# A change to a kernel

A Trainium2 kernel in Tile for eight cores. Each change is traced through the code before it is run; then its result is given, and at the end why.

## The inputs

From the reference program:

~~~python
kernel_name = 'mk_prb_d2_jaxref_r8_cb4391'
~~~

The reference program's inputs, by name, type and shape, before any split over the cores:

~~~text
L0_attn_x: bfloat16 [2, 1024, 128]
L0_attn_ln_w: bfloat16 [128]
L0_attn_ln_b: bfloat16 [128]
L0_attn_qkv_w: bfloat16 [384, 128]
L0_attn_qkv_b: bfloat16 [384]
L0_attn_out_w: bfloat16 [128, 128]
L0_attn_out_b: bfloat16 [128]
L0_ffn_gate_w: bfloat16 [128, 64]
L0_ffn_gate_b: bfloat16 [64]
L0_ffn_w1: bfloat16 [64, 128, 512]
L0_ffn_b1: bfloat16 [64, 512]
L0_ffn_w2: bfloat16 [64, 512, 128]
L0_ffn_b2: bfloat16 [64, 128]
L1_attn_W_rvk: bfloat16 [384, 128]
L1_attn_W_out: bfloat16 [128, 128]
L1_attn_time_decay: bfloat16 [128]
L1_attn_time_first: bfloat16 [128]
L1_ffn_Wg: bfloat16 [128, 8]
L1_ffn_W1: bfloat16 [8, 128, 256]
L1_ffn_b1: bfloat16 [8, 256]
L1_ffn_W2: bfloat16 [8, 256, 128]
L1_ffn_b2: bfloat16 [8, 128]
~~~

## The kernel

This version passes the check below.

~~~python
import numpy as np
import ml_dtypes
import concourse.bass as bass
from concourse import mybir
F32 = mybir.dt.float32
BF = mybir.dt.bfloat16
I32 = mybir.dt.int32
AF = mybir.ActivationFunctionType
OP = mybir.AluOpType
AX = mybir.AxisListType
GROUPS = [list(range(8))]
LN2 = 0.6931471805599453
def input_shard_spec():
    e8 = ("core_a", "core_b", "hbm")
    return {
        "L0_ffn_w1": (e8, None, None),
        "L0_ffn_b1": (e8, None),
        "L0_ffn_w2": (e8, None, None),
        "L0_ffn_b2": (e8, None),
    }
def _consts():
    r = np.arange(128)
    ident = np.eye(128)
    us = (r[:, None] < r[None, :]).astype(np.float32)
    ones = np.ones((128, 128))
    blk8 = (r[:, None] // 8 == r[None, :] // 8).astype(np.float32)
    iota_c = np.ascontiguousarray(np.broadcast_to((np.arange(512) // 8 - 128)[None, :], (128, 512))).astype(ml_dtypes.bfloat16)
    cb = np.concatenate([ident, blk8, us, ones], axis=1).astype(ml_dtypes.bfloat16)
    wt = np.zeros((2, 16, 8, 16, 8), np.float32)
    for b in range(2):
        for s0 in range(16):
            for s1 in range(16):
                if (s0 // 2) ^ (4 * b) < (s1 // 2) ^ (4 * b):
                    for e in range(8):
                        wt[b, s0, e, s1, e] = 1
    wt = wt.reshape(256, 128).astype(ml_dtypes.bfloat16)
    cf = np.zeros((128, 20 + 256), np.float32)
    for s in range(4):
        cf[:, s] = 16 * s + r // 8 - 128
    for e in range(8):
        cf[:, 4 + e] = r % 8 == e
    for v in range(8):
        cf[:, 12 + v] = (r // 8) % 8 == v
    cf[:, 20:] = np.arange(256)[None, :]
    c8 = np.zeros((128, 512 + 1024), np.float32)
    for e in range(8):
        c8[e, 0:512] = np.arange(512) % 8 == e
        c8[e, 512:] = np.arange(1024) // 128 == e
    c8 = c8.astype(ml_dtypes.bfloat16)
    ct = np.zeros((8, 16), np.float32)
    for me in range(8):
        for q in range(8):
            if q // 4 == me // 4 and q < me:
                ct[me, q] = (me - 1 - q) * 256
            else:
                ct[me, 8 + q] = -1.0e30
    return cb, cf, c8, ct, iota_c, wt
def kernel(tc, ins, outs):
    nc = tc.nc
    out = outs[0].rearrange("b n d -> (b n) d")
    xf = ins["L0_attn_x"].rearrange("b n d -> (b n) d")
    V, S, G, T = nc.vector, nc.scalar, nc.gpsimd, nc.tensor
    cb_np, cf_np, c8_np, ct_np, io_np, wt_np = _consts()
    d_cb = nc.inline_tensor(cb_np, "k_cb")
    scr = nc.dram_tensor("k_scr", [128, 2048], BF)
    d_cf = nc.inline_tensor(cf_np, "k_cf")
    d_c8 = nc.inline_tensor(c8_np, "k_c8")
    d_ct = nc.inline_tensor(ct_np, "k_ct")
    d_io = nc.inline_tensor(io_np, "k_io")
    d_wt = nc.inline_tensor(wt_np, "k_wt")
    with tc.sbuf_pool(name="sb", bufs=1) as sb, \
            tc.sbuf_pool(name="wk", bufs=2) as wk, \
            tc.sbuf_pool(name="ep", bufs=3) as ep, \
            tc.psum_pool(name="pS", bufs=2) as pS, \
            tc.psum_pool(name="pO", bufs=1) as pO, \
            tc.psum_pool(name="pM", bufs=3) as pM:
        def st(shape, dt, name):
            return sb.tile(shape, dt, name=name)
        def ps1(shape=(128, 512), dt=F32):
            return pM.tile(list(shape), dt, name="m", tag="m")
        cols = [0.0]
        def MM(o, lhsT, rhs, **kw):
            n = 1
            for d in rhs.shape[1:]:
                n *= d
            cols[0] += n * lhsT.shape[0] / 128.0
            T.matmul(o, lhsT=lhsT, rhs=rhs, **kw)
        def ps2():
            return pS.tile([128, 1024], F32, name="S", tag="S")
        pid = nc.sync.partition_id()
        bat = pid // 4
        xs = st([128, 18, 128], BF, "xs")
        cb = st([128, 512], BF, "cb")
        S.dma_start(out=cb[:], in_=d_cb[:, :])
        qw = st([128, 3, 128], BF, "qw")
        S.dma_start(out=qw[:], in_=ins["L0_attn_qkv_w"].rearrange("(a p) d -> p a d", p=128))
        nc.sync.dma_start(out=xs[:, 0:8, :].rearrange("p (a j) d -> p a (j d)", j=2),
                          in_=xf[bass.ds(bat * 1024, 1024), :].rearrange("(a p j) d -> p a (j d)", p=128, j=2))
        nc.sync.dma_start(out=xs[:, 8:10, :], in_=xf[bass.ds(pid * 256, 256), :].rearrange("(p h) d -> p h d", h=2))
        nc.sync.dma_start(out=xs[:, 10:18, :].rearrange("p (a j) d -> p a (j d)", j=2),
                          in_=xf[bass.ds((1 - bat) * 1024, 1024), :].rearrange("(a p j) d -> p a (j d)", p=128, j=2))
        qbr = st([128, 384], BF, "qbr")
        V.memset(qbr[:], 0.0)
        S.dma_start(out=qbr[0:1, :], in_=ins["L0_attn_qkv_b"][:].unsqueeze(0))
        S.preload_act_table_set("natural_log_exp_and_others")
        lnw = st([128, 2], BF, "lnw")
        gw = st([128, 72], BF, "gw")
        qb = st([128, 1], BF, "qb")
        gbb = st([128, 72], BF, "gbb")
        cf = st([128, 276], F32, "cf")
        with nc.allow_non_contiguous_dma(reason="small parameter vectors"):
            G.dma_start(out=lnw[:, 0:1], in_=ins["L0_attn_ln_w"][:].unsqueeze(1))
            G.dma_start(out=lnw[:, 1:2], in_=ins["L0_attn_ln_b"][:].unsqueeze(1))
            G.dma_start(out=gw[:, 0:64], in_=ins["L0_ffn_gate_w"][:, :])
            G.dma_start(out=cf[:], in_=d_cf[:, :])
            nc.sync.dma_start(out=gw[:, 64:72], in_=ins["L0_ffn_gate_w"][:, bass.ds(pid * 8, 8)])
            nc.sync.dma_start(out=gbb[:, 64:72], in_=ins["L0_ffn_gate_b"][bass.ds(pid * 8, 8)].unsqueeze(0).to_broadcast([128, 8]))
            G.dma_start(out=gbb[:, 0:64], in_=ins["L0_ffn_gate_b"][:].unsqueeze(0).to_broadcast([128, 64]))
            G.dma_start(out=qb[:], in_=ins["L0_attn_qkv_b"][256:384].unsqueeze(1))
        wt = st([128, 128], BF, "wt")
        nc.sync.dma_start(out=wt[:], in_=d_wt[bass.ds(bat * 128, 128), :])
        iota_c = st([128, 512], BF, "iota_c")
        nc.sync.dma_start(out=iota_c[:], in_=d_io[:, :])
        c8 = st([128, 1536], BF, "c8")
        nc.sync.dma_start(out=c8[:], in_=d_c8[:, :])
        w1 = st([128, 8, 512], BF, "w1")
        nc.sync.dma_start(out=w1[:], in_=ins["L0_ffn_w1"].rearrange("e d h -> d e h"))
        w2 = st([128, 8, 4, 128], BF, "w2")
        nc.sync.dma_start(out=w2[:].rearrange("p e t d -> p e (t d)"),
                          in_=ins["L0_ffn_w2"].rearrange("e (p t) d -> p e (t d)", p=128))
        b1 = st([128, 512], BF, "b1")
        b2 = st([128, 128], BF, "b2")
        ow = st([128, 128], BF, "ow")
        nc.sync.dma_start(out=ow[:], in_=ins["L0_attn_out_w"][:, :])
        obb = st([128, 128], BF, "obb")
        nc.sync.dma_start(out=obb[:], in_=ins["L0_attn_out_b"][:].unsqueeze(0).to_broadcast([128, 128]))
        rw = st([128, 3, 128], BF, "rw")
        nc.sync.dma_start(out=rw[:], in_=ins["L1_attn_W_rvk"].rearrange("(a p) d -> p a d", p=128))
        row = st([128, 128], BF, "row")
        nc.sync.dma_start(out=row[:], in_=ins["L1_attn_W_out"][:, :])
        tdf = st([128, 2], BF, "tdf")
        with nc.allow_non_contiguous_dma(reason="small parameter vectors"):
            nc.sync.dma_start(out=tdf[:, 0:1], in_=ins["L1_attn_time_decay"][:].unsqueeze(1))
            nc.sync.dma_start(out=tdf[:, 1:2], in_=ins["L1_attn_time_first"][:].unsqueeze(1))
        wg = st([128, 8], BF, "wg")
        nc.sync.dma_start(out=wg[:], in_=ins["L1_ffn_Wg"][:, :])
        m1 = st([128, 8, 256], BF, "m1")
        nc.sync.dma_start(out=m1[:], in_=ins["L1_ffn_W1"].rearrange("e d h -> d e h"))
        m2 = st([128, 8, 2, 128], BF, "m2")
        nc.sync.dma_start(out=m2[:].rearrange("p e t d -> p e (t d)"),
                          in_=ins["L1_ffn_W2"].rearrange("e (p t) d -> p e (t d)", p=128))
        mb1 = st([128, 256], BF, "mb1")
        mb2 = st([128, 1024], BF, "mb2")
        ct = st([128, 16], F32, "ct")
        nc.sync.dma_start(out=ct[:], in_=d_ct[bass.ds(pid, 1), :].to_broadcast([128, 16]))
        ident = cb[:, 0:128]
        blk8 = cb[:, 128:256]
        us = cb[:, 256:384]
        ones = cb[:, 384:512]
        ind_e = c8[:, 0:512]
        sel8 = c8[:, 512:1536]
        epsc = st([128, 4], F32, "epsc")
        G.memset(epsc[:, 0:1], 1e-5)
        G.memset(epsc[:, 1:2], 1e-10)
        G.memset(epsc[:, 2:3], 8 * LN2)
        G.memset(epsc[:, 3:4], 1.0)
        zw = st([128, 1], BF, "zw")
        V.memset(zw[:], 0.0)
        def keep(o):
            MM(o[:, 0:256], lhsT=zw[:, 0:1].to_broadcast([128, 128]), rhs=ident[:, 0:1].to_broadcast([128, 256]), start=False, stop=False, skip_group_check=True)
        v32 = st([128, 8, 16, 32], BF, "v32")
        V.memset(v32[:], 0.0)
        V.memset(v32[:, :, :, 8:9], 1.0)
        def warm(n):
            t = ps1()
            for _ in range(n):
                T.matmul(t[:], lhsT=zw[:, 0:1].to_broadcast([128, 128]), rhs=zw[:, 0:1].to_broadcast([128, 512]), start=True, stop=True, skip_group_check=True)
        def stats(x_ap, n, name):
            s6 = st([128, n, 6], F32, name + "6")
            for i in range(n):
                V.bn_stats(s6[:, i, :], x_ap[:, i, :])
            mean = st([128, n], F32, name + "m")
            dm = st([128, n], F32, name + "d")
            v = st([128, n], F32, name + "v")
            V.tensor_tensor(dm[:], s6[:, :, 1], s6[:, :, 4], op=OP.subtract)
            V.tensor_tensor(mean[:], s6[:, :, 1], s6[:, :, 4], op=OP.add)
            V.tensor_tensor(v[:], s6[:, :, 2], s6[:, :, 5], op=OP.add)
            V.scalar_tensor_tensor(dm[:], dm[:], 32.0, dm[:], op0=OP.mult, op1=OP.mult)
            V.tensor_tensor(v[:], v[:], dm[:], op=OP.add)
            V.tensor_scalar(mean[:], mean[:], 0.5, None, op0=OP.mult)
            return mean, v
        def rstd(v, n, name, scale=1.0 / 128, eps=0):
            t = st([128, n], F32, name + "l")
            r = st([128, n], F32, name + "r")
            S.activation(t[:], v[:], AF.Ln, bias=epsc[:, eps:eps + 1], scale=scale)
            S.activation(r[:], t[:], AF.Exp, scale=-0.5)
            return r
        man = tc.manual_schedule(engines={mybir.EngineType.PE, mybir.EngineType.Activation, mybir.EngineType.DVE})
        man.__enter__()
        warm(5)
        pw = ps1([128, 1024], BF)
        for a in range(3):
            T.transpose(pw[:, a * 128:(a + 1) * 128], qw[:, a, :], ident)
        wqT = st([128, 3, 128], BF, "wqT")
        S.copy(wqT[:].rearrange("p a b -> p (a b)"), pw[:, 0:384])
        lnwf = st([128, 2], F32, "lnwf")
        V.tensor_copy(lnwf[:], lnw[:])
        slot = list(range(8)) + list(range(10, 18))
        xT = st([128, 16, 128], BF, "xT")
        s6a = st([128, 10, 6], F32, "s6a")
        am = st([128, 10], F32, "am")
        av = st([128, 10], F32, "av")
        ad = st([128, 10], F32, "ad")
        al = st([128, 10], F32, "al")
        ar = st([128, 10], F32, "ar")
        r1 = st([128, 10], F32, "r1")
        def bn10(lo, hi):
            for i in range(lo, hi):
                V.bn_stats(s6a[:, i, :], xs[:, (i + 8) % 10, :])
        def stats10(lo, hi):
            z = slice(lo, hi)
            V.tensor_tensor(ad[:, z], s6a[:, z, 1], s6a[:, z, 4], op=OP.subtract)
            V.tensor_tensor(av[:, z], s6a[:, z, 2], s6a[:, z, 5], op=OP.add)
            V.scalar_tensor_tensor(ad[:, z], ad[:, z], 32.0, ad[:, z], op0=OP.mult, op1=OP.mult)
            V.tensor_tensor(av[:, z], av[:, z], ad[:, z], op=OP.add)
            V.tensor_tensor(am[:, z], s6a[:, z, 1], s6a[:, z, 4], op=OP.add)
            V.tensor_scalar(am[:, z], am[:, z], 0.5, None, op0=OP.mult)
        def rs10(lo, hi):
            z = slice(lo, hi)
            S.activation(al[:, z], av[:, z], AF.Ln, bias=epsc[:, 1:2], scale=(1 + 1e-5) / 128)
            S.activation(ar[:, z], al[:, z], AF.Exp, scale=-0.5)
        s6b = st([128, 8, 6], F32, "s6b")
        sm2 = st([128, 8], F32, "sm2")
        sv2 = st([128, 8], F32, "sv2")
        sd2 = st([128, 8], F32, "sd2")
        rl = st([128, 8], F32, "rl")
        r1b = st([128, 8], F32, "r1b")
        def bn8(lo, hi):
            for i in range(lo, hi):
                V.bn_stats(s6b[:, i, :], xs[:, 10 + i, :])
        def stats8():
            V.tensor_tensor(sd2[:], s6b[:, :, 1], s6b[:, :, 4], op=OP.subtract)
            V.tensor_tensor(sv2[:], s6b[:, :, 2], s6b[:, :, 5], op=OP.add)
            V.scalar_tensor_tensor(sd2[:], sd2[:], 32.0, sd2[:], op0=OP.mult, op1=OP.mult)
            V.tensor_tensor(sv2[:], sv2[:], sd2[:], op=OP.add)
            V.tensor_tensor(sm2[:], s6b[:, :, 1], s6b[:, :, 4], op=OP.add)
            V.tensor_scalar(sm2[:], sm2[:], 0.5, None, op0=OP.mult)
        xn2 = st([128, 10, 128], BF, "xn2")
        hT = st([128, 1280], BF, "hT")
        def h_t(lo, n, act):
            pt = pO.tile([128, 1024], BF, name="hq", tag="O") if n == 2 and lo >= 6 else ps1([128, 1024], BF)
            for i in range(n):
                T.transpose(pt[:, i * 128:(i + 1) * 128], xn2[:, lo + i, :], ident)
            if act:
                S.activation(hT[:, lo * 128:(lo + n) * 128], pt[:, 0:n * 128], AF.Identity, bias=lnwf[:, 1:2], scale=lnwf[:, 0:1])
            else:
                V.tensor_scalar(hT[:, lo * 128:(lo + n) * 128], pt[:, 0:n * 128], lnwf[:, 0:1], lnwf[:, 1:2], op0=OP.mult, op1=OP.add)
        def qk_bias(w, n, two):
            if two:
                t = ps2()
                u, ss = t[:, 0:n], t[:, 512:512 + n]
            elif n == 256:
                t = ps1()
                u, ss = t[:, 0:n], t[:, 256:256 + n]
            else:
                u, ss = ps1()[:], ps1()[:]
            T.matmul(u, lhsT=qbr[:, w * 128:(w + 1) * 128], rhs=ones[:, 0:1].to_broadcast([128, n]), start=True, stop=False)
            return u, ss
        def qk_norm(dst, w, src, n, name, uss):
            u, ss = uss
            T.matmul(u, lhsT=wqT[:, w, :], rhs=src, start=False, stop=True)
            yield
            sq = st([128, n], BF, name + "sq")
            S.activation(sq[:], u, AF.Square)
            yield
            T.matmul(ss, lhsT=blk8, rhs=sq[:], start=True, stop=True)
            lg = st([128, n], F32, name + "lg")
            S.activation(lg[:], ss, AF.Ln, scale=65536.0)
            rn = st([128, n], F32, name + "rn")
            S.activation(rn[:], lg[:], AF.Exp, scale=-0.5, bias=epsc[:, 2:3])
            V.scalar_tensor_tensor(dst, rn[:], 1e12, u, op0=OP.min, op1=OP.mult)
            yield
        qT = st([128, 256], BF, "qT")
        kT = st([128, 1024], BF, "kT")
        qm = st([128, 2, 8, 128], BF, "qm")
        lgt = st([128, 16, 72], F32, "lgt")
        t8 = st([128, 16, 8], F32, "t8")
        lps = {}
        def logits(i0):
            pl = lps[i0] = ps1()
            for i in range(4):
                MM(pl[:, i * 72:(i + 1) * 72], lhsT=xT[:, i0 + i, :], rhs=gch[:], start=True, stop=False)
                MM(pl[:, i * 72:(i + 1) * 72], lhsT=xT[:, i0 + i, :], rhs=gcl[:], start=False, stop=True)
        def lgraw(i0):
            S.copy(lgt[:, i0:i0 + 4, :].rearrange("p i e -> p (i e)"), lps[i0][:, 0:288])
        def r_all():
            S.activation(al[:], av[:], AF.Ln, bias=epsc[:, 0:1], scale=1.0 / 128)
            S.activation(r1[:], al[:], AF.Exp, scale=-0.5)
        def x_mm(k):
            pt = ps1([128, 1024], BF)
            for i in range(8):
                T.transpose(pt[:, i * 128:(i + 1) * 128], xs[:, slot[8 * k + i], :], ident)
            return pt
        def x_cp(pt, k, q, n):
            S.copy(xT[:, 8 * k + q:8 * k + q + n, :].rearrange("p a b -> p (a b)"), pt[:, q * 128:(q + n) * 128])
        def v_proj(k):
            pv = ps1()
            for i in range(4):
                T.matmul(pv[:, i * 128:(i + 1) * 128], lhsT=hT[:, (4 * k + i) * 128:(4 * k + i + 1) * 128], rhs=wqT[:, 2, :], start=True, stop=True)
            V.tensor_copy(v32[:, 4 * k:4 * k + 4, :, 0:8], pv[:].rearrange("p (i h d) -> p i h d", i=4, d=8))
        fz = [pO.tile([128, 512], F32, name="fz", tag="O")]
        def fill(n):
            for _ in range(n):
                T.matmul(fz[0][:, 0:128], lhsT=zw[:, 0:1].to_broadcast([128, 128]), rhs=zw[:, 0:1].to_broadcast([128, 128]), start=True, stop=True, skip_group_check=True)
        fill(3)
        p0 = x_mm(0)
        x_cp(p0, 0, 0, 8)
        bn10(0, 4)
        stats10(0, 4)
        rs10(0, 4)
        bq = qk_bias(0, 256, True)
        bk = qk_bias(1, 256, True)
        pg = ps1()
        T.matmul(pg[:, 0:72], lhsT=ones, rhs=gw[:], start=True, stop=True)
        gc = st([128, 72], F32, "gc")
        gch = st([128, 72], BF, "gch")
        gcl = st([128, 72], BF, "gcl")
        def xn2_v(p):
            i = (p + 8) % 10
            V.tensor_scalar(xn2[:, i, :], xs[:, i, :], am[:, p:p + 1], ar[:, p:p + 1], op0=OP.subtract, op1=OP.mult)
        V.scalar_tensor_tensor(gc[:], pg[:, 0:72], -1.0 / 128, gw[:], op0=OP.mult, op1=OP.add)
        V.tensor_copy(gch[:], gc[:])
        V.tensor_tensor(gcl[:], gc[:], gch[:], op=OP.subtract)
        bn10(4, 6)
        for p in range(4):
            xn2_v(p)
        p1 = x_mm(1)
        x_cp(p1, 1, 0, 4)
        fill(3)
        logits(0)
        fill(2)
        h_t(8, 2, True)
        bn10(6, 8)
        h_t(0, 2, False)
        lgraw(0)
        x_cp(p1, 1, 4, 4)
        fz[0] = pO.tile([128, 512], F32, name="fz", tag="O")
        fill(2)
        gq = qk_norm(qT[:], 0, hT[:, 1024:1280], 256, "q", bq)
        gk = qk_norm(kT[:, 0:256], 1, hT[:, 0:256], 256, "k0", bk)
        next(gq)
        next(gk)
        next(gq)
        next(gk)
        bn10(8, 10)
        stats10(4, 10)
        logits(4)
        logits(8)
        fill(3)
        bn8(0, 2)
        rs10(4, 10)
        lgraw(4)
        for p in range(4, 8):
            xn2_v(p)
        next(gq)
        for v in range(4):
            V.tensor_scalar(qm[:, :, v, :], qT[:].rearrange("p (h t) -> p h t", h=2), cf[:, 12 + v:13 + v], 0.0, op0=OP.mult, op1=OP.add)
        for v in range(4, 8):
            G.tensor_scalar(qm[:, :, v, :], qT[:].rearrange("p (h t) -> p h t", h=2), cf[:, 12 + v:13 + v], 0.0, op0=OP.mult, op1=OP.add)
        next(gk)
        h_t(2, 4, False)
        kb = qk_bias(1, 512, False)
        lgraw(8)
        r_all()
        bn8(2, 4)
        fill(4)
        def second_keys():
            g = qk_norm(kT[:, 256:768], 1, hT[:, 256:768], 512, "k1", kb)
            next(g)
            next(g)
            for p in (8, 9):
                xn2_v(p)
            h_t(6, 2, False)
            v_proj(0)
            bn8(4, 8)
            yield
            stats8()
            next(g)
            yield
            v_proj(1)
            logits(12)
            S.activation(rl[:], sv2[:], AF.Ln, bias=epsc[:, 0:1], scale=1.0 / 128)
            S.activation(r1b[:], rl[:], AF.Exp, scale=-0.5)
            route_a()
            yield
            lgraw(12)
            g = qk_norm(kT[:, 768:1024], 1, hT[:, 768:1024], 256, "k2", qk_bias(1, 256, False))
            next(g)
            next(g)
            route_b()
            yield
            next(steps)
            next(g)
            for i in range(16):
                G.tensor_scalar(xn[:, i, :], xs[:, slot[i], :], sr[:, i:i + 1], nmr[:, i:i + 1], op0=OP.mult, op1=OP.add)
            S.activation(wd[:], tdf[:, 0:1], AF.Exp)
            G.tensor_scalar(wd[:], wd[:], -1.0, 0.0, op0=OP.mult, op1=OP.add)
            G.tensor_copy(uf[:], tdf[:, 1:2])
            yield
        sr = st([128, 16], F32, "sr")
        nmr = st([128, 16], F32, "nmr")
        xn = st([128, 16, 128], BF, "xn")
        gbf = st([128, 72], F32, "gbf")
        wT = st([128, 5, 128], BF, "wT")
        owT, roT = wT[:, 0, :], wT[:, 4, :]
        obF = st([128, 128], F32, "obF")
        base = st([128, 2, 128], F32, "base")
        wd = st([128, 1], F32, "wd")
        uf = st([128, 1], F32, "uf")
        tw = st([128, 256], F32, "tw")
        wB = st([128, 256], F32, "wB")
        def scale_max(E, i0, r_):
            E.tensor_tensor(lgt[:, i0:i0 + 8, :], lgt[:, i0:i0 + 8, :], r_.unsqueeze(2).to_broadcast([128, 8, 72]), op=OP.mult)
            E.tensor_tensor(lgt[:, i0:i0 + 8, :], lgt[:, i0:i0 + 8, :], gbf[:].unsqueeze(1).to_broadcast([128, 8, 72]), op=OP.add)
            for i in range(i0, i0 + 8):
                V.max(t8[:, i, :], lgt[:, i, 0:64])
        def route_a():
            G.tensor_copy(gbf[:], gbb[:])
            G.tensor_copy(sr[:, 0:8], r1[:, 2:10])
            scale_max(G, 0, sr[:, 0:8])
        def route_b():
            G.tensor_copy(sr[:, 8:16], r1b[:])
            scale_max(V, 8, r1b[:])
            G.tensor_tensor(nmr[:, 0:8], am[:, 2:10], r1[:, 2:10], op=OP.mult)
            G.tensor_tensor(nmr[:, 8:16], sm2[:], r1b[:], op=OP.mult)
            for z in (slice(0, 8), slice(8, 16)):
                G.tensor_scalar(nmr[:, z], nmr[:, z], -1.0, 0.0, op0=OP.mult, op1=OP.add)
            G.memset(b1[:], 0.0)
            nc.sync.dma_start(out=b1[0:8, :], in_=ins["L0_ffn_b1"][:, :])
            G.memset(b2[:], 0.0)
            nc.sync.dma_start(out=b2[0:8, :], in_=ins["L0_ffn_b2"][:, :])
            G.memset(mb1[:], 0.0)
            nc.sync.dma_start(out=mb1[0:8, :], in_=ins["L1_ffn_b1"][:, :])
            G.memset(mb2[:], 0.0)
            nc.sync.dma_start(out=mb2[0:1, :], in_=ins["L1_ffn_b2"].rearrange("e d -> (e d)").unsqueeze(0))
        def consts2():
            pw2 = ps1([128, 1024], BF)
            T.transpose(pw2[:, 0:128], ow[:], ident)
            for a in range(3):
                T.transpose(pw2[:, (1 + a) * 128:(2 + a) * 128], rw[:, a, :], ident)
            T.transpose(pw2[:, 512:640], row[:], ident)
            V.tensor_copy(wT[:].rearrange("p a b -> p (a b)"), pw2[:, 0:640])
            yield
            po = ps1()
            T.matmul(po[:, 0:128], lhsT=qb[:, 0:1].to_broadcast([128, 128]), rhs=owT, start=True, stop=True)
            V.tensor_tensor(obF[:], po[:, 0:128], obb[:], op=OP.add)
            for h in range(2):
                V.tensor_scalar(base[:, h, :], xs[:, 8 + h, :], am[:, h:h + 1], r1[:, h:h + 1], op0=OP.subtract, op1=OP.mult)
            V.tensor_tensor(base[:], base[:], xs[:, 8:10, :], op=OP.add)
            V.tensor_tensor(base[:], base[:], obF[:].unsqueeze(1).to_broadcast([128, 2, 128]), op=OP.add)
            V.tensor_scalar(tw[:], cf[:, 20:276], wd[:, 0:1], None, op0=OP.mult)
            V.tensor_scalar(wB[:], cf[:, 20:276], 0.0, wd[:, 0:1], op0=OP.mult, op1=OP.add)
        rcv = st([128, 8, 256], BF, "rcv")
        def moe():
            mk = st([128, 16, 8], BF, "mk")
            V.tensor_tensor(mk[:], lgt[:, :, 64:72], t8[:, :, 2:3].to_broadcast([128, 16, 8]), op=OP.is_ge)
            eg = st([128, 16, 11], F32, "eg")
            G.tensor_tensor(eg[:, :, 0:8], lgt[:, :, 64:72], t8[:, :, 0:1].to_broadcast([128, 16, 8]), op=OP.subtract)
            G.tensor_tensor(eg[:, :, 8:11], t8[:, :, 0:3], t8[:, :, 0:1].to_broadcast([128, 16, 3]), op=OP.subtract)
            yield 0
            mkp = mk[:].rearrange("p (k j) e -> p k j e", j=2)
            pt_ = ps1()
            MM(pt_[:, 0:128], lhsT=mk[:].rearrange("p i e -> p (i e)"), rhs=ones, start=True, stop=True)
            totB = st([128, 128], BF, "totB")
            V.tensor_copy(totB[:], pt_[:, 0:128])
            pp = ps1()
            pp4 = pp[:, 0:128].rearrange("p (k j e) -> p k j e", j=2, e=8)
            for j in range(2):
                MM(pp4, lhsT=us, rhs=mkp[:, :, j:j + 1, :].to_broadcast([128, 8, 2, 8]), start=(j == 0), stop=False, skip_group_check=True)
            MM(pp4[:, :, 1, :], lhsT=ident, rhs=mkp[:, :, 0, :], start=False, stop=False, skip_group_check=True)
            yield 0
            MM(pp[:, 0:128], lhsT=totB[:], rhs=wt[:], start=False, stop=True, skip_group_check=True)
            posm = st([128, 2, 8, 8], BF, "posm")
            for j in range(2):
                V.scalar_tensor_tensor(posm[:, j, :, :], mkp[:, :, j, :], -128.0, pp4[:, :, j, :], op0=OP.mult, op1=OP.add)
            P = st([128, 2, 8, 64, 8], BF, "P")
            it3 = iota_c[:].rearrange("p (c e) -> p c e", e=8)
            def pbuild(eng, j, k0, n):
                eng.tensor_tensor(P[:, j, k0:k0 + n, :, :], posm[:, j, k0:k0 + n, :].unsqueeze(2).to_broadcast([128, n, 64, 8]),
                                  it3.unsqueeze(1).to_broadcast([128, n, 64, 8]), op=OP.is_equal)
            for k0 in range(2):
                for j in range(2):
                    pbuild(V, j, k0, 1)
            posx = st([128, 2, 8, 8], BF, "posx")
            for j in range(2):
                V.scalar_tensor_tensor(posx[:, j, :, :].rearrange("p e k -> p k e"), mkp[:, :, j, :], -128.0, pp4[:, :, j, :], op0=OP.mult, op1=OP.add)
            def spread():
                ppt = ps1([128, 1024], BF)
                for j in range(2):
                    T.transpose(ppt[0:64, j * 128:(j + 1) * 128], posx[:, j, :, :].rearrange("p e k -> p (e k)"), ident)
                posT = st([64, 128, 2], BF, "posT")
                V.tensor_copy(posT[:].rearrange("q p j -> q j p"), ppt[0:64, 0:256].rearrange("q (j p) -> q j p", j=2))
                nc.sync.dma_start(out=scr[:, :].rearrange("(c e) (k t) -> (e k) c t", e=8, k=8),
                                  in_=posT[:].rearrange("q p j -> q (p j)").unsqueeze(1).to_broadcast([64, 16, 256]))
                for hb in range(2):
                    src0 = bat * 4 if hb == 0 else (1 - bat) * 4
                    nc.sync.dma_start(out=PB[:, 4 * hb:4 * hb + 4, :].rearrange("p k t -> p (k t)"), in_=scr[:, bass.ds(src0 * 256, 1024)])
                for j in range(2):
                    pbuild(V, j, 5, 3)
            PB = st([128, 8, 256], BF, "PB")
            yield 0
            c2 = consts2()
            pb = ps1()
            order = [(k, j) for k in range(8) for j in range(2)]
            for i, (k, j) in enumerate(order):
                MM(pb[:], lhsT=xn[:, 2 * k + j, :], rhs=P[:, j, k, :, :].rearrange("p c e -> p (c e)"), start=(i == 0), stop=(i == 15))
                if i == 7:
                    S.activation(eg[:], eg[:], AF.Exp)
                    gd = st([128, 16], F32, "gd")
                    V.tensor_reduce(gd[:], eg[:, :, 8:11], axis=AX.X, op=OP.add)
                    gdr = st([128, 16], F32, "gdr")
                    V.reciprocal(gdr[:], gd[:])
                    gt = st([128, 16, 8], BF, "gt")
                    G.tensor_tensor(eg[:, :, 0:8], eg[:, :, 0:8], gdr[:].unsqueeze(2).to_broadcast([128, 16, 8]), op=OP.mult)
                    G.tensor_tensor(gt[:], eg[:, :, 0:8], mk[:], op=OP.mult)
                if i == 1:
                    for b in range(2):
                        pbuild(V, b, 2, 3)
                if i == 3:
                    spread()
                if i in (9, 11, 13):
                    next(c2, None)
                if i % 2 == 1:
                    yield 0
            bufT = st([128, 64, 8], BF, "bufT")
            V.tensor_copy(bufT[:].rearrange("p c e -> p (c e)"), pb[:])
            PT = st([128, 4, 2048], BF, "PT")
            for s in range(4):
                V.tensor_scalar(PT[:, s, :], PB[:].rearrange("p k t -> p (k t)"), cf[:, s:s + 1], None, op0=OP.is_equal)
            yield 0
            hTs = st([128, 4, 64, 8], BF, "hTs")
            phs = []
            def ffn1(ht):
                ph = ps1()
                MM(ph[:], lhsT=b1[:, ht::4], rhs=ind_e, start=True, stop=False, skip_group_check=True)
                for e in range(8):
                    MM(ph[:, e::8], lhsT=w1[:, e, ht::4], rhs=bufT[:, :, e], start=False, stop=(e == 7), skip_group_check=True)
                phs.append(ph)
            def gelu(ht):
                S.activation(hTs[:, ht, :, :].rearrange("p c e -> p (c e)"), phs[ht][:], AF.Gelu)
            for ht in range(3):
                ffn1(ht)
                yield 0
            for ht in range(3):
                gelu(ht)
            pgs = ps2()
            for s in range(4):
                for i, (k, j) in enumerate(order):
                    MM(pgs[:, s * 8:(s + 1) * 8], lhsT=P[:, j, k, s * 16:(s + 1) * 16, :].rearrange("p c e -> p (c e)"),
                             rhs=gt[:, 2 * k + j, :], start=(i == 0), stop=(i == 15))
            gsm = st([128, 4, 8], F32, "gsm")
            V.tensor_tensor(gsm[:], pgs[:, 0:32].rearrange("p (s e) -> p s e", e=8), cf[:, 4:12].unsqueeze(1).to_broadcast([128, 4, 8]), op=OP.mult)
            gsl = st([128, 4], F32, "gsl")
            V.tensor_reduce(gsl[:], gsm[:], axis=AX.X, op=OP.add)
            ffn1(3)
            gelu(3)
            S.preload_act_table_set("natural_log_exp_and_others")
            for _ in range(2):
                keep(obuf[max(obuf)])
            py = ps1()
            MM(py[:], lhsT=b2[:], rhs=ind_e, start=True, stop=False, skip_group_check=True)
            for ht in range(4):
                for e in range(8):
                    MM(py[:, e::8], lhsT=w2[:, e, ht, :], rhs=hTs[:, ht, :, e], start=False, stop=(e == 7 and ht == 3), skip_group_check=True)
            yT = st([128, 512], BF, "yT")
            V.tensor_copy(yT[:], py[:])
            yield 0
            pyt = ps1([128, 1024], BF)
            for s in range(4):
                T.transpose(pyt[:, s * 128:(s + 1) * 128], yT[:, s * 128:(s + 1) * 128], ident)
            y = st([128, 4, 128], BF, "y")
            for s in range(4):
                V.tensor_scalar(y[:, s, :], pyt[:, s * 128:(s + 1) * 128], gsl[:, s:s + 1], None, op0=OP.mult)
            yield 0
            snd = st([128, 8, 256], BF, "snd")
            for k in range(4):
                pc = ps1()
                for i in range(4):
                    ti = 4 * k + i
                    for s in range(4):
                        MM(pc[:, i * 128:(i + 1) * 128], lhsT=PT[:, s, (ti // 2) * 256 + ti % 2:(ti // 2) * 256 + 256:2],
                                 rhs=y[:, s, :], start=(s == 0), stop=(s == 3))
                    if i % 2 == 1:
                        yield 0
                V.tensor_copy(snd[:, 2 * k:2 * k + 2, :].rearrange("p c f -> p (c f)"), pc[:])
            with tc.collective(replica_groups=GROUPS, shared_outs=[rcv[:]], sems=1) as cc:
                (sem,) = cc.sems
                n = cc.remote_dma_broadcast_einops(rcv[:], snd[:], remote_sem=sem, rearrange="R p S f -> S p R f")
                cc.wait_inc(sem, n, acquire=[rcv[:]])
        Pf = st([128, 257], F32, "Pf")
        Af = st([128, 257], F32, "Af")
        Bf = st([128, 257], F32, "Bf")
        G.memset(Pf[:, 0:1], -1.0e38)
        G.memset(Af[:, 0:1], 0.0)
        G.memset(Bf[:, 0:1], 0.0)
        M0 = st([128, 256], F32, "M0")
        N0 = st([128, 256], F32, "N0")
        D0 = st([128, 256], F32, "D0")
        SG = st([128, 256], F32, "SG")
        MR = st([128, 256], F32, "MR")
        x1m = st([128, 2, 128], F32, "x1m")
        xb = st([128, 2, 128], F32, "xb")
        def tposes(pq, oh, ol, gs):
            for g in gs:
                MM(pq[:, g * 128:(g + 1) * 128], lhsT=oh[:, g * 128:(g + 1) * 128], rhs=ident, start=True, stop=False)
                MM(pq[:, g * 128:(g + 1) * 128], lhsT=ol[:, g * 128:(g + 1) * 128], rhs=ident, start=False, stop=True)
        rsum = []
        def sum_received():
            px = pO.tile([128, 512], F32, name="px", tag="O")
            for r in range(8):
                T.matmul(px[:, 0:256], lhsT=ident, rhs=rcv[:, r, :], start=(r == 0), stop=(r == 7))
            rsum.append(px)
        def finish_attention(half):
            oh = wk.tile([128, 512], BF, name="oh")
            ol = wk.tile([128, 512], BF, name="ol")
            if half == 0:
                of = st([128, 512], F32, "of")
                S.copy(of[:], obuf[0][:])
                yield
                G.tensor_copy(oh[:], of[:])
                G.tensor_tensor(ol[:], of[:], oh[:], op=OP.subtract)
                yield
                pq = ps1()
                tposes(pq, oh, ol, range(4))
            else:
                def grp(t, gp):
                    return t[:].rearrange("p (a b t) -> p a b t", a=2, b=2)[:, :, gp, :]
                V.tensor_copy(grp(oh, 0), grp(obuf[1], 0))
                V.tensor_tensor(grp(ol, 0), grp(obuf[1], 0), grp(oh, 0), op=OP.subtract)
                yield
                pq = ps1()
                tposes(pq, oh, ol, (0, 2))
                yield
                V.tensor_copy(grp(oh, 1), grp(obuf[1], 1))
                V.tensor_tensor(grp(ol, 1), grp(obuf[1], 1), grp(oh, 1), op=OP.subtract)
                fill(2)
                tposes(pq, oh, ol, (1, 3))
                fill(3)
            O3 = pq[:].rearrange("p (h d) -> p h d", d=32)
            rd = wk.tile([128, 16], F32, name="rd")
            V.reciprocal(rd[:], O3[:, :, 8])
            on = wk.tile([128, 128], BF, name="on")
            V.tensor_tensor(on[:].rearrange("p (h d) -> p h d", d=8), O3[:, :, 0:8], rd[:].unsqueeze(2).to_broadcast([128, 16, 8]), op=OP.mult)
            ok = wk.tile([128, 16], F32, name="ok")
            V.tensor_scalar(ok[:], O3[:, :, 8], 1e-20, None, op0=OP.is_ge)
            V.scalar_tensor_tensor(okm[:, half * 16:half * 16 + 16], O3[:, :, 8], 1e20, ok[:], op0=OP.is_le, op1=OP.mult)
            yield
            if half:
                project(on, half, ok_count)
                sum_received()
                fill(24)
            else:
                onT = project_t(on)
                yield
                project_o(onT, half)
            yield
        okm = st([128, 32], BF, "okm")
        oki = st([1, 1], I32, "oki")
        pok = []
        def ok_count():
            pok.append(ps1())
            T.matmul(pok[0][0:1, 0:32], lhsT=ones[:, 0:1], rhs=okm[:], start=True, stop=True)
        def project_t(on, between=None):
            pt = ps1([128, 1024], BF)
            T.transpose(pt[:, 0:128], on[:], ident)
            if between:
                between()
            onT = wk.tile([128, 128], BF, name="onT")
            V.tensor_copy(onT[:], pt[:, 0:128])
            if between:
                with nc.allow_low_precision(reason="a count up to 4096 is exact"):
                    V.tensor_reduce(oki[:], pok[0][0:1, 0:32], axis=AX.X, op=OP.add)
            return onT
        def project_o(onT, half):
            px = ps1()
            MM(px[:, 0:128], lhsT=onT[:], rhs=owT, start=True, stop=True)
            V.tensor_tensor(xb[:, half, :], px[:, 0:128], base[:, half, :], op=OP.add)
        def project(on, half, between=None):
            project_o(project_t(on, between), half)
        def true_max_attention():
            onA = [xn2[:, h, :] for h in range(2)]
            with tc.For_i(0, 8) as v:
                for half in range(2):
                    qd = xn2[:, 2 + half, :]
                    V.tensor_copy(qd, qm[:, half, bass.ds(v, 1), :].rearrange("p o t -> p (o t)"))
                    for gi in range(2):
                        s_ = ps2()
                        for c in range(2):
                            T.matmul(s_[:, c * 512:(c + 1) * 512], lhsT=qd[64 * gi:64 * gi + 64, :],
                                     rhs=kT[64 * gi:64 * gi + 64, c * 512:(c + 1) * 512], start=True, stop=True)
                        mx = wk.tile([128, 1], F32, name="mx")
                        V.tensor_reduce(mx[:], s_[:], axis=AX.X, op=OP.max)
                        V.tensor_scalar(mx[:], mx[:], -float(8 ** 0.5), None, op0=OP.mult)
                        ex = ep.tile([128, 1024], BF, name="E", tag="E")
                        S.activation(ex[:], s_[:], AF.Exp, bias=mx[:, 0:1], scale=float(8 ** 0.5))
                        pt = ps1([128, 1024], BF)
                        for j in range(8):
                            T.transpose(pt[:, j * 128:(j + 1) * 128], ex[:, j * 128:(j + 1) * 128], ident)
                        eT = ep.tile([128, 1024], BF, name="ET", tag="E")
                        V.tensor_copy(eT[:], pt[:])
                        po = ps1()
                        for j in range(8):
                            T.matmul(po[:, 0:9], lhsT=eT[:, j * 128:(j + 1) * 128],
                                     rhs=v32[:, j, bass.ds(v + 8 * gi, 1), 0:9].rearrange("p o d -> p (o d)"), start=(j == 0), stop=(j == 7))
                        rz = wk.tile([128, 1], F32, name="rz")
                        V.reciprocal(rz[:], po[:, 8:9])
                        V.tensor_scalar(onA[half][:, bass.ds(v * 8 + 64 * gi, 8)], po[:, 0:8], rz[:, 0:1], None, op0=OP.mult)
            for half in range(2):
                project(onA[half], half)
        units = [(half, 2 * jj + j, gp) for half in range(2) for jj in range(4) for gp in range(2) for j in range(2)]
        stile, etile = {}, {}
        def a_s(u):
            half, j, gp = units[u]
            s_ = ps2()
            for gi in range(2):
                MM(s_[:, gi * 512:(gi + 1) * 512], lhsT=kT[64 * gi:64 * gi + 64, j * 128:(j + 1) * 128],
                   rhs=qm[64 * gi:64 * gi + 64, half, 4 * gp:4 * gp + 4, :].rearrange("p v t -> p (v t)"), start=True, stop=True)
            stile[u] = s_
        def a_exp(u):
            e_ = ep.tile([128, 2, 4, 128], BF, name="E", tag="E")
            S.activation(e_[:].rearrange("p g v t -> p (g v t)"), stile[u][:], AF.Exp, scale=float(8 ** 0.5))
            etile[u] = e_
        def a_pv(u):
            half, j, gp = units[u]
            if u % 16 == 0:
                obuf[half] = pO.tile([128, 512], F32, name="O", tag="O")
            for gi in range(2):
                g = 2 * gi + gp
                cols[0] += 128
                for v in range(4):
                    T.matmul(obuf[half][32 * v:32 * v + 32, g * 128:(g + 1) * 128], lhsT=v32[:, j, 4 * g + v, :], rhs=etile[u][:, gi, v, :],
                        start=(j == 0 and g == 0), stop=(j == 7), skip_group_check=True)
        obuf = {}
        steps = moe()
        fin1 = finish_attention(1)
        sk = second_keys()
        fin0 = finish_attention(0)
        hold, live = 0, True
        a_s(0)
        for u in range(32):
            cols[0] = 0.0
            a_exp(u)
            late = False
            if u < 31 and not late:
                a_s(u + 1)
            next(sk, None)
            def pvs():
                if u == 18:
                    a_pv(16)
                if u > 0 and u != 17:
                    a_pv(u - 1)
                if late:
                    a_s(u + 1)
            if not late:
                pvs()
            if u < 7:
                pass
            elif live and hold == 0:
                try:
                    hold = next(steps)
                except StopIteration:
                    live = False
            else:
                hold = max(0, hold - 1)
            if u in (17, 18, 24, 26, 27, 28):
                next(fin0, None)
            if u == 30:
                next(fin1)
            if u == 31:
                for _ in steps:
                    pass
            if u > 0 and u != 17 and u != 31:
                goal = (1100 if u < 6 else 1050) - late * 1280
                while cols[0] < goal:
                    keep(obuf[max(obuf)])
            if late:
                pvs()
        a_pv(31)
        fz[0] = ps2()
        next(fin1)
        for _ in steps:
            pass
        for _ in fin1:
            pass
        px = rsum[0]
        x1 = st([128, 2, 128], F32, "x1")
        mv = st([128, 2, 2], F32, "mv")
        s6 = st([128, 2, 6], F32, "s6")
        rs = st([128, 2], F32, "rs")
        xh = st([128, 2, 128], BF, "xh")
        xw = st([128, 2, 128], F32, "xw")
        nm = st([128, 2], F32, "nm")
        def norm1():
            V.tensor_tensor(x1[:].rearrange("p h d -> p (h d)"), px[:, 0:256], xb[:].rearrange("p h d -> p (h d)"), op=OP.add)
            for h in range(2):
                V.bn_stats(s6[:, h, :], x1[:, h, :])
            for h in range(2):
                V.bn_aggr(mv[:, h, :], s6[:, h, :])
            S.activation(rs[:], mv[:, :, 1], AF.Ln, bias=epsc[:, 0:1])
            S.activation(rs[:], rs[:], AF.Exp, scale=-0.5)
            for h in range(2):
                V.tensor_scalar(xh[:, h, :], x1[:, h, :], mv[:, h, 0:1], rs[:, h:h + 1], op0=OP.subtract, op1=OP.mult)
            V.scalar_tensor_tensor(nm[:], mv[:, :, 0], -1.0, rs[:], op0=OP.mult, op1=OP.mult)
        norm1()
        man.__exit__(None, None, None)
        n_ok = nc.values_load(oki[0:1, 0:1], min_val=0, max_val=4096)
        with tc.If(n_ok < 4096):
            true_max_attention()
            norm1()
        man2 = tc.manual_schedule(engines={mybir.EngineType.PE, mybir.EngineType.Activation, mybir.EngineType.DVE})
        man2.__enter__()
        pt = ps1([128, 1024], BF)
        for h in range(2):
            T.transpose(pt[:, h * 128:(h + 1) * 128], xh[:, h, :], ident)
        xnT = st([128, 256], BF, "xnT")
        V.tensor_copy(xnT[:].rearrange("c (p h) -> c h p", h=2), pt[:, 0:256].rearrange("c (h p) -> c h p", h=2))
        for h in range(2):
            G.tensor_scalar(xw[:, h, :], x1[:, h, :], rs[:, h:h + 1], nm[:, h:h + 1], op0=OP.mult, op1=OP.add)
        xl = st([128, 2, 128], BF, "xl")
        G.tensor_tensor(xl[:], xw[:], xh[:], op=OP.subtract)
        kvr = ps2()
        k_, v_, r_ = kvr[:, 0:256], kvr[:, 512:768], kvr[:, 768:1024]
        T.matmul(k_, lhsT=wT[:, 3, :], rhs=xnT[:], start=True, stop=True)
        T.matmul(r_, lhsT=wT[:, 1, :], rhs=xnT[:], start=True, stop=True)
        T.matmul(v_, lhsT=wT[:, 2, :], rhs=xnT[:], start=True, stop=True)
        hm = st([128, 2, 8, 256], BF, "hm")
        pzs = []
        def zmm(i):
            q, t = i // 2, i % 2
            pz = ps1()
            T.matmul(pz[:], lhsT=mb1[:, t::2], rhs=sel8.rearrange("k (e t) -> k e t", e=8)[:, 2 * q:2 * q + 2, 0:1].to_broadcast([128, 2, 256]), start=True, stop=False, skip_group_check=True)
            for e in range(2):
                T.matmul(pz[:, e * 256:(e + 1) * 256], lhsT=m1[:, 2 * q + e, t::2], rhs=xnT[:], start=False, stop=(e == 1), skip_group_check=True)
            pzs.append(pz)
        def zrelu(i, dve=False):
            q, t = i // 2, i % 2
            dst = hm[:, t, 2 * q:2 * q + 2, :].rearrange("p e t -> p (e t)")
            if dve:
                V.tensor_scalar(dst, pzs[i][:], 0.0, None, op0=OP.max)
            else:
                S.activation(dst, pzs[i][:], AF.Relu)
        ea = st([128, 4, 256], F32, "ea")
        ee = st([128, 4, 256], F32, "ee")
        ev = st([128, 2, 256], F32, "ev")
        cs = st([128, 3], F32, "cs")
        sa = st([128, 256], F32, "sa")
        V.tensor_tensor_scan(Pf[:, 1:257], wB[:], k_, Pf[:, 0:1], op0=OP.add, op1=OP.max)
        for i in range(3):
            zmm(i)
        zrelu(0)
        G.tensor_copy(cs[:, 0:1], Pf[:, 256:257])
        V.tensor_tensor(ea[:, 1, :], k_, Pf[:, 1:257], op=OP.subtract)
        S.activation(ee[:, 1, :], ea[:, 1, :], AF.Exp)
        V.scalar_tensor_tensor(ea[:, 0, :], Pf[:, 0:256], wd[:, 0:1], Pf[:, 1:257], op0=OP.add, op1=OP.subtract)
        S.activation(ee[:, 0, :], ea[:, 0, :], AF.Exp)
        zrelu(1)
        V.scalar_tensor_tensor(M0[:], k_, uf[:, 0:1], Pf[:, 0:256], op0=OP.add, op1=OP.max)
        zmm(3)
        V.tensor_tensor(ev[:, 0, :], ee[:, 1, :], v_, op=OP.mult)
        V.tensor_tensor_scan(Bf[:, 1:257], ee[:, 0, :], ee[:, 1, :], Bf[:, 0:1], op0=OP.mult, op1=OP.add)
        G.tensor_copy(cs[:, 2:3], Bf[:, 256:257])
        V.tensor_tensor_scan(Af[:, 1:257], ee[:, 0, :], ev[:, 0, :], Af[:, 0:1], op0=OP.mult, op1=OP.add)
        V.tensor_copy(cs[:, 1:2], Af[:, 256:257])
        ca = st([128, 8, 3], F32, "ca")
        with tc.collective(replica_groups=GROUPS, shared_outs=[ca[:]], sems=1) as cc:
            (sem,) = cc.sems
            n = cc.remote_dma_broadcast_einops(ca[:], cs[:], remote_sem=sem, repeat="R p f -> S p R f")
            cc.wait_inc(sem, n, acquire=[ca[:]])
        V.scalar_tensor_tensor(ea[:, 3, :], k_, uf[:, 0:1], M0[:], op0=OP.add, op1=OP.subtract)
        G.tensor_tensor(ea[:, 2, :], Pf[:, 0:256], M0[:], op=OP.subtract)
        TM = st([128, 256], F32, "TM")
        G.tensor_tensor(TM[:], tw[:], M0[:], op=OP.subtract)
        ptl = pO.tile([128, 1024], BF, name="ptl", tag="O")
        for h in range(2):
            T.transpose(ptl[:, h * 128:(h + 1) * 128], xl[:, h, :], ident)
        xlT = st([128, 256], BF, "xlT")
        zrelu(2)
        zmm(4)
        S.copy(xlT[:], ptl[:, 0:256])
        zrelu(3)
        zmm(5)
        zrelu(4)
        zmm(6)
        zrelu(5)
        plg = pO.tile([128, 512], F32, name="plg", tag="O")
        for h in range(2):
            T.matmul(plg[:, 8 * h:8 * h + 8], lhsT=xnT[:, h::2], rhs=wg[:], start=True, stop=False)
            T.matmul(plg[:, 8 * h:8 * h + 8], lhsT=xlT[:, 128 * h:128 * h + 128], rhs=wg[:], start=False, stop=True)
        lg = st([128, 2, 8], F32, "lg")
        g8 = st([128, 2, 8], F32, "g8")
        ge = st([128, 2, 8], F32, "ge")
        gs = st([128, 2], F32, "gs")
        gk = st([128, 2, 8], F32, "gk")
        S.activation(ee[:, 3, :], ea[:, 3, :], AF.Exp)
        V.tensor_copy(lg[:].rearrange("p h e -> p (h e)"), plg[:, 0:16])
        for h in range(2):
            V.max(g8[:, h, :], lg[:, h, :])
        V.tensor_tensor(ge[:], lg[:], g8[:, :, 0:1].to_broadcast([128, 2, 8]), op=OP.subtract)
        S.activation(ge[:], ge[:], AF.Exp)
        S.activation(ee[:, 2, :], ea[:, 2, :], AF.Exp)
        zrelu(6)
        zmm(7)
        V.tensor_tensor(gk[:], lg[:], g8[:, :, 1:2].to_broadcast([128, 2, 8]), op=OP.is_ge)
        V.tensor_tensor(ev[:, 1, :], ee[:, 3, :], v_, op=OP.mult)
        V.tensor_reduce(gs[:], ge[:], axis=AX.X, op=OP.add)
        V.reciprocal(gs[:], gs[:])
        V.tensor_tensor(gk[:], gk[:], gs[:].unsqueeze(2).to_broadcast([128, 2, 8]), op=OP.mult)
        V.tensor_tensor(ge[:], ge[:], gk[:], op=OP.mult)
        G.tensor_tensor(D0[:], ee[:, 2, :], Bf[:, 0:256], op=OP.mult)
        G.tensor_tensor(D0[:], D0[:], ee[:, 3, :], op=OP.add)
        V.tensor_tensor(N0[:], ee[:, 2, :], Af[:, 0:256], op=OP.mult)
        V.tensor_tensor(N0[:], N0[:], ev[:, 1, :], op=OP.add)
        def second(q, h):
            pm = ps1()
            T.matmul(pm[:], lhsT=ones, rhs=mb2[:, q * 512:(q + 1) * 512], start=True, stop=False, skip_group_check=True)
            for e in range(4):
                for t in range(2):
                    T.matmul(pm[:, e * 128:(e + 1) * 128], lhsT=hm[:, t, 4 * q + e, h::2], rhs=m2[:, 4 * q + e, t, :],
                             start=False, stop=(e == 3 and t == 1), skip_group_check=True)
            pms[q, h] = pm
        pms, prods = {}, {}
        def acc(q, h):
            pr = st([128, 4, 128], BF, "pr%d%d" % (q, h))
            V.tensor_tensor(pr[:], pms[q, h][:].rearrange("p (e d) -> p e d", d=128),
                            ge[:, h, 4 * q:4 * q + 4].unsqueeze(2).to_broadcast([128, 4, 128]), op=OP.mult)
            prods[q, h] = pr
        def acc_s(q, h):
            pr = st([128, 4, 128], BF, "pr%d%d" % (q, h))
            for e in range(4):
                S.activation(pr[:, e, :], pms[q, h][:, e * 128:(e + 1) * 128], AF.Copy, scale=ge[:, h, 4 * q + e:4 * q + e + 1])
            prods[q, h] = pr
        def summ(q, h):
            for e in range(4):
                T.matmul(pf[:, h * 512:h * 512 + 128], lhsT=ident, rhs=prods[q, h][:, e, :], start=(q == 0 and e == 0), stop=False)
        pf = ps2()
        second(0, 0)
        zrelu(7)
        S.activation(sa[:], r_, AF.Abs)
        S.activation(SG[:], sa[:], AF.Exp, scale=-1.0)
        S.activation(SG[:], SG[:], AF.Ln, bias=epsc[:, 3:4])
        second(0, 1)
        nw = st([128, 8], F32, "nw")
        G.tensor_scalar(nw[:], ct[:, 0:8], wd[:, 0:1], 0.0, op0=OP.mult, op1=OP.add)
        G.tensor_tensor(nw[:], nw[:], ct[:, 8:16], op=OP.add)
        cl = st([128, 8], F32, "cl")
        V.tensor_tensor(cl[:], ca[:, :, 0], nw[:], op=OP.add)
        cp = st([128, 1], F32, "cp")
        V.tensor_reduce(cp[:], cl[:], axis=AX.X, op=OP.max)
        fa = st([128, 256], F32, "fa")
        V.tensor_scalar(fa[:], TM[:], cp[:, 0:1], 60.0, op0=OP.add, op1=OP.min)
        V.tensor_scalar(cl[:], cl[:], cp[:, 0:1], None, op0=OP.subtract)
        fe = st([128, 256], F32, "fe")
        S.activation(fe[:], fa[:], AF.Exp)
        S.activation(cl[:], cl[:], AF.Exp)
        acc_s(0, 0)
        V.scalar_tensor_tensor(MR[:], r_, 0.0, SG[:], op0=OP.min, op1=OP.subtract)
        cw = st([128, 2, 8], F32, "cw")
        V.tensor_tensor(cw[:], ca[:, :, 1:3].rearrange("p r f -> p f r"), cl[:].unsqueeze(1).to_broadcast([128, 2, 8]), op=OP.mult)
        cab = st([128, 2], F32, "cab")
        V.tensor_reduce(cab[:], cw[:], axis=AX.X, op=OP.add)
        V.scalar_tensor_tensor(D0[:], fe[:], cab[:, 1:2], D0[:], op0=OP.mult, op1=OP.add)
        S.activation(D0[:], D0[:], AF.Ln)
        V.scalar_tensor_tensor(N0[:], fe[:], cab[:, 0:1], N0[:], op0=OP.mult, op1=OP.add)
        second(1, 0)
        V.tensor_tensor(D0[:], MR[:], D0[:], op=OP.subtract)
        S.activation(D0[:], D0[:], AF.Exp)
        acc(0, 1)
        second(1, 1)
        acc_s(1, 0)
        summ(0, 0)
        yw = st([128, 256], BF, "yw")
        V.tensor_tensor(yw[:], N0[:], D0[:], op=OP.mult)
        summ(0, 1)
        summ(1, 0)
        acc(1, 1)
        summ(1, 1)
        x2 = st([128, 256], BF, "x2")
        for h in range(2):
            T.matmul(pf[:, h * 512:h * 512 + 128], lhsT=yw[:, h::2], rhs=roT, start=False, stop=True)
        V.tensor_tensor(x2[:].rearrange("p (h d) -> p h d", h=2), pf[:].rearrange("p (h d) -> p h d", h=2)[:, :, 0:128], x1[:], op=OP.add)
        man2.__exit__(None, None, None)
        ev_ = st([128, 8, 256], BF, "every")
        with tc.collective(replica_groups=GROUPS, shared_outs=[ev_[:]], sems=1) as cc:
            (sem,) = cc.sems
            n = cc.remote_dma_broadcast_einops(ev_[:], x2[:], remote_sem=sem, repeat="R p f -> S p R f")
            cc.wait_inc(sem, n, acquire=[ev_[:]])
        nc.sync.dma_start(out=out.rearrange("(r p h) d -> p r (h d)", h=2, p=128), in_=ev_[:])
~~~

## The check

Each version is built for the chip and then run in the instruction-level simulator with its race detector on. The run must end, and the outputs must be finite and agree with the reference within bounds. A version can fail by a data race, a semaphore race, a deadlock, NaN or inf, wrong values, a read of memory that it has not written, or a refusal by the build. The simulator fills memory that was never written with NaN and refuses most reads of bytes that still belong to an earlier tile. Tile gives a tile its slot at its first write; tiles of one tag take their slots in the order in which the code first writes them, while other ready work may be reordered; a deadlock over slots is found when the kernel is built.

## Change 1, to the kernel above

~~~diff
--- before.py
+++ after.py
@@ -658,7 +658,7 @@
             if half:
                 project(on, half, ok_count)
                 sum_received()
-                fill(24)
+                fill(34)
             else:
                 onT = project_t(on)
                 yield
@@ -822,6 +822,7 @@
         pt = ps1([128, 1024], BF)
         for h in range(2):
             T.transpose(pt[:, h * 128:(h + 1) * 128], xh[:, h, :], ident)
+        warm(2)
         xnT = st([128, 256], BF, "xnT")
         V.tensor_copy(xnT[:].rearrange("c (p h) -> c h p", h=2), pt[:, 0:256].rearrange("c (h p) -> c h p", h=2))
         for h in range(2):
~~~

### Trace

1. The diff, hunk by hunk.
 - Hunk 1: in `finish_attention`, branch `if half:`, `fill(24)` becomes `fill(34)`. This adds ten PE matmuls into `fz[0][:, 0:128]`, which at that point is a tag "S" tile of `pS` (two banks per tile, two slots), with `zw` as both operands.
 - Hunk 2: `warm(2)` is inserted in the second manual section, after the two transposes into `pt` and before the copy into `xnT`. It takes one new tag "m" tile of `pM` (`bufs=3`, one bank) and issues two N=512 matmuls from `zw`.

2. Hunk 1, which tile do the fills hit? After the loop the code runs `a_pv(31)`, then `fz[0] = ps2()`, then `next(fin1)`. The first advance of `fin1`, at u == 30, ends at the yield before `pq` and contains no fill. So `fill(2)` writes the new S tile first, then `fill(3)`, then `fill(34)`. The two earlier S tiles, `stile[30]` and `stile[31]`, were read by `a_exp(30)` and `a_exp(31)`, both issued earlier in ACT order. The slot is therefore obtainable before any fill, and the count 34 does not enter into that.

3. Are the ten extra matmuls legal and in bounds? lhsT is `zw[:, 0:1].to_broadcast([128, 128])`, bf16 in SBUF. rhs has 128 columns, and the output is 128 fp32 columns, 512 bytes within one 2 KiB bank. Each has `start=True, stop=True`, so each overwrites. The product is 0 × 0, since `V.memset(zw[:], 0.0)` wrote it. Nothing reads this tile, so neither values nor NaN can escape.

4. Could a `start=True` fill clear the bits of an open group? The Trainium skill says that `first_mm` clears the bits of the 2 KiB bank it writes, on the quadrants written. The open data at that point is `px` from `sum_received()`, a tag "O" tile in another bank, and its group closed at `r == 7`. `norm1` on DVE reads `px` while the fills write an S bank. No bank is shared, so neither a collision nor a cleared group results.

5. Does a longer fill block a later S tile? Later writers are `ps2()` in `true_max_attention`, then `kvr`, then `pf`. The fills have no consumer and wait for nothing after themselves, so the `fz[0]` tile is released when PE finishes them. `kvr` comes after the 34th fill anyway. This closes as time only.

6. Hunk 2, slots of tag "m". Before it, the tag's tiles are `pok[0]`, the `project` tiles and, on the conditional path, those of `true_max_attention`. Each has its reader before `pt`: `oki` reduces `pok[0]`, `xb` reads the projection. First-write order is now `pt`, `t`, zmm(0), zmm(1), zmm(2).
 With three slots, `pt`, `t` and zmm(0) fit. zmm(1) and zmm(2) need the slots of `pt` and `t`. `pt` is freed by `V.tensor_copy(xnT...)`, which stands before every zmm and waits only for the transposes. `t` is freed by its own two matmuls. So where could a cycle arise?

7. Follow on: zmm(3) needs the slot of zmm(0), read by `zrelu(0)`, which is written before `zmm(3)` on ACT. zmm(4) follows `zrelu(1)` and `zrelu(2)`; zmm(5) follows `zrelu(3)`. At each zmm(i) for i ≥ 3, the reader of zmm(i-3) has already been issued. `t` adds no live tile past its second matmul, so no wait points backwards.

8. Is `warm`'s access clean? `t[:]` is 512 fp32, exactly one bank, and rhs is `[128, 512]` broadcast of `zw`. Both matmuls are PE to one bank; the skill states that matmuls complete in program order, so the overwrite is ordered. The DVE copy reads `pt` in a different bank, since two live tiles hold different slots. The tile is never read, just as `fz[0]` is not, and its release depends only on its writers.

9. Is `zw` still its own memory? `zw` comes from `st`, pool `sb` with `bufs=1`, under a unique name, so no other tile shares its tag. The later read, past `tc.If`, only extends its life. The name `warm` is defined in the kernel body before the first manual section, and it uses only PE, which the second `manual_schedule` covers.

10. Does the inserted PE work disturb data? `xnT`, `kvr` and `zmm` read `pt`, `wT`, `mb1`, `sel8`, `m1` and `xnT`, none of which `warm` writes. Outputs are arithmetically the same. The change keeps PE busy, a plain clock-warming step.

11. Weighing: no fault was found. The riskiest new access is the extra tag "m" tile in front of the three zmm tiles; it is closed by `V.tensor_copy(xnT[:]...)` standing before them and by `t` needing no reader. The forecast is that the version passes.

Verdict before the run: it passes the check (chance of passing: 96 in 100).

### Result

The version passed the check.

## Why change 1 passed

A near version deadlocked:

~~~text
concourse.bass_interp.DeadlockException: Deadlock detected!
Tile S_1439 (needed by I-1425, BassTileConditionalBlock from kernel.py::817) is waiting for a slot of tag 'S' (without tag= or offset=, a tile's tag is its name) of pool 'pS' (bufs=2); only 1 of that tag's slots is held (by S_1316), but this control-flow block can't start until as many are free as its body uses.
If the tiles on a line above must be live at the same time, raise bufs= for their tag or give some of them another tag.
Core 0, ins I-1591, InstMatmult from kernel.py::824 deadlocked waiting for instruction I-1585, InstTensorScalarPtr from kernel.py::812 to complete in instruction I-1591
[cut]
~~~

From that version to this one:

~~~diff
--- before.py
+++ after.py
@@ -823,5 +823,5 @@
         for h in range(2):
             T.transpose(pt[:, h * 128:(h + 1) * 128], xh[:, h, :], ident)
-        fill(6)
+        warm(2)
         xnT = st([128, 256], BF, "xnT")
         V.tensor_copy(xnT[:].rearrange("c (p h) -> c h p", h=2), pt[:, 0:256].rearrange("c (h p) -> c h p", h=2))
~~~

The dummy matmuls of `warm(2)` stand after the block `with tc.If(n_ok < 4096):`. That block's body draws on tag "S" through `s_ = ps2()` in `true_max_attention`, and `pS` has `bufs=2`. The message states the deciding rule: the control-flow block cannot start until as many slots are free as its body uses.

The change most easily breaks if a tag "S" tile made before the block is used again after it. `fz[0] = ps2()` is such a tile, but here its last use is `fill(34)` inside `finish_attention`, before the block, so its slot can be released in time. `warm` takes a fresh tile by `t = ps1()`, tag "m", first written after the block. It therefore holds nothing across the block.

The near version had `fill(6)` in that place, which writes `fz[0]` again. One slot, held by S_1316 (likely that tile), then stayed held until matmuls placed after the block, while I-1425 waited for S_1439. The matmul I-1591, likely the transpose of `xh`, waited behind `norm1`'s I-1585. The single line that differs removes this cycle. It was found at build, so no program reached a chip.

Later "m" tiles are safe too: `V.tensor_copy(xnT...` frees `pt`, and `t` has no reader.

The trace in hindsight. The outcome was right, but the decisive risk was only half reached. Step 5 lists `ps2()` in `true_max_attention` as a later writer and says the fill tile "is released when PE finishes them"; that holds because `fill(34)` stands before the block. It does not state that the conditional block needs its slots free before it can start, and it closes "as time only". Step 6 rightly places the first write of `t` after the conditional path, and its three-slot count holds. Step 11 names the "m" tile in front of the zmm tiles as the riskiest access, whereas the near version's run points at a tag "S" tile kept live across the block. The pass settles the slot doubts of steps 5 to 7 for this build; nothing about the chip is settled.

To carry over. When dummy matmuls are added after a `tc.If`, check whether their target tile was first written before the block and shares a tag with tiles of its body, because the block starts only when enough of that tag's slots are free.
